# A change to a kernel

A Trainium2 kernel in Tile for eight cores. Each change is traced through the code before it is run; then its result is given, and at the end why.

## The inputs

From the reference program:

~~~python
kernel_name = 'mk_decoder_postln_d1_seqx_r8_6c7853'
~~~

The reference program's inputs, by name, type and shape, before any split over the cores:

~~~text
x: bfloat16 [32, 64, 256]
ctx_512: bfloat16 [32, 64, 64]
L0_attn_Wq: bfloat16 [256, 256]
L0_attn_bq: bfloat16 [256]
L0_attn_Wk: bfloat16 [256, 256]
L0_attn_bk: bfloat16 [256]
L0_attn_Wv: bfloat16 [256, 256]
L0_attn_bv: bfloat16 [256]
L0_attn_Wo: bfloat16 [256, 256]
L0_attn_bo: bfloat16 [256]
L0_attn_alibi_slopes: bfloat16 [16]
L0_ffn_gate_w: bfloat16 [64, 256]
L0_ffn_w_gate_up: bfloat16 [64, 352, 256]
L0_ffn_w_down: bfloat16 [64, 256, 176]
L0_ffn_ws_gate_up: bfloat16 [704, 256]
L0_ffn_ws_down: bfloat16 [256, 352]
~~~

## The kernel

This version passes the check below.

~~~python
import numpy as np
import concourse.bass as bass
from concourse import mybir
from concourse.kernels.custom_comms import mesh
BF = mybir.dt.bfloat16
F16 = mybir.dt.float16
F32 = mybir.dt.float32
ALU = mybir.AluOpType
AF = mybir.ActivationFunctionType
AX = mybir.AxisListType
C = 64
CAP = 64
HC = 48
ORDER = ("a1 b1 k a2 w4 a3 b2 a4 b3 a5 b4 w3 a6 a7 b5 a8 w3 a9 b6 a10 w3 b7 a11 z a12 b8 a13 a14 b9 a15 b10 b11 "
         "a16 b12 w2 b13 a17 b14 b15 a18 w2 b16 a19 b17 s w5 a20 b18 a21 b19 t P b20 b21 R Q S")
W = dict(x=7, w=2, s=3, v=8, k=3)
NEG = -30000.0
def input_shard_spec():
    ax = ("core_a", "core_b", "hbm")
    return {
        "x": (ax, None, None),
        "ctx_512": (ax, None, None),
        "L0_ffn_w_gate_up": (ax, None, None),
        "L0_ffn_w_down": (ax, None, None),
    }
def bc(ap, axis, n):
    u = ap.unsqueeze(axis)
    shape = list(u.shape)
    shape[axis] = n
    return u.broadcast_to(shape)
def np_bf16(a):
    import ml_dtypes
    return np.asarray(a, dtype=np.float32).astype(ml_dtypes.bfloat16)
def kernel(tc, ins, outs):
    nc = tc.nc
    G = [list(range(8))]
    V, S, PL, PE = nc.vector, nc.scalar, nc.gpsimd, nc.tensor
    p = np.arange(128)
    ident_np = np.eye(128)
    tri_np = (p[:, None] < p[None, :]).astype(np.float32)
    causal_np = np.where((p[:, None] % 64) >= np.arange(64)[None, :], 0.0, NEG).astype(np.float16)
    kmask_np = (p[:, None] // 8 % 4 == np.arange(4)[None, :]).astype(np.float32)
    pos = np.tile(np.arange(64), 4)
    posr_np = np.zeros((128, 256))
    posr_np[0], posr_np[1], posr_np[2] = 1.0, pos, -pos
    aug = np.zeros((128, 2, 4, 4, 32), np.float32)
    aug[2, 0, :, :, 17] = 1.0
    aug[1, 1, :, :, 16] = 1.0
    import ml_dtypes
    words = np.concatenate([
        np_bf16(ident_np).view(np.uint16), np_bf16(tri_np).view(np.uint16), causal_np.view(np.uint16),
        np_bf16(posr_np).view(np.uint16), kmask_np.view(np.uint16).reshape(128, 8)], 1)
    ctab = nc.inline_tensor(np.ascontiguousarray(words).view(ml_dtypes.bfloat16), name="ctab")
    rtab = nc.inline_tensor(np_bf16(aug.reshape(128, 1024)), name="rtab")
    sel_np = (np.arange(64)[:, None, None] % 32 == np.arange(8)[None, :, None]) * np.ones((64, 8, 64))
    stab = nc.inline_tensor(np_bf16(sel_np.reshape(64, 512)), name="stab")
    with tc.sbuf_pool(name="sb", bufs=1) as sb, tc.sbuf_pool(name="wk", bufs=2) as wk, \
            tc.psum_pool(name="ps", bufs=6) as ps, tc.psum_pool(name="pa", bufs=1) as pa:
        def T(shape, dt, name, tag=None):
            return sb.tile(shape, dt, name=name, tag=tag or name)
        def PS(shape, dt, name):
            return ps.tile(shape, dt, name=name, tag="ps")
        def zero(eng, ap):
            eng.memset(ap, 0.0)
        xflat = ins["x"][:].rearrange("b s d -> (b s) d")
        dum = T([128, 8], F32, "dum")
        augt = T([128, 2, 4, 128], BF, "augt")
        WqP = T([128, 2, 2, 512], BF, "WqP", tag="QT")
        wsrc = T([128, 512], BF, "wsrc")
        V.memset(wsrc[:].bitcast(F32), 1.0)
        V.memset(dum[:], 0.0)
        def warm(n, out=None):
            if n:
                if out is None:
                    out = PS([128, 512], F32, "wt")[:]
                for _ in range(n):
                    PE.matmul(out, lhsT=wsrc[:, 0:128], rhs=wsrc[:], start=True, stop=True, skip_group_check=True)
        x_tm = T([128, 2, 256], BF, "x_tm")
        nc.scalar.dma_start(out=x_tm[:], in_=xflat.rearrange("(t p) d -> p t d", p=128))
        WT = {n: T([128, 2, 256], BF, n + "T") for n in ("Wq", "Wk", "Wv", "Wo")}
        for n in ("Wq", "Wk", "Wv", "Wo"):
            nc.sync.dma_start_transpose(out=WT[n][:], in_=ins["L0_attn_" + n][:, :])
        ct = T([128, 584], BF, "ct")
        nc.scalar.dma_start(out=ct[:], in_=ctab[:, :])
        ident, tri = ct[:, 0:128], ct[:, 128:256]
        cmt = ct[:, 256:320].bitcast(F16)
        posr = ct[:, 320:576]
        cft = ct[:, 576:584].bitcast(F32)
        nc.scalar.dma_start(out=augt[:].rearrange("p a g c -> p (a g c)"), in_=rtab[:, :])
        S.activation(dum[:, 0:1], dum[:, 1:2], AF.Tanh)
        bia = T([1, 5, 256], BF, "bia")
        for i, n in enumerate(("bq", "bk", "bv", "bo")):
            PL.dma_start(out=bia[:, i, :], in_=ins["L0_attn_" + n][:].rearrange("(o c) -> o c", o=1))
        PL.dma_start(out=bia[:, 4, 0:16], in_=ins["L0_attn_alibi_slopes"][:].rearrange("(o h) -> o h", o=1))
        ctx_dup = T([128, 4, 64], BF, "ctx_dup")
        cb2 = ins["ctx_512"][:].rearrange("b s d -> s b d")
        PL.dma_start(out=ctx_dup[0:64], in_=cb2)
        PL.dma_start(out=ctx_dup[64:128], in_=cb2)
        sel = T([64, 8, 64], BF, "sel")
        PL.dma_start(out=sel[:], in_=stab[:, :].rearrange("p (h k) -> p h k", h=8))
        gT = T([128, 2, 64], BF, "gT")
        nc.sync.dma_start_transpose(out=gT[:], in_=ins["L0_ffn_gate_w"][:, :])
        wsT = T([128, 2, 704], BF, "wsT")
        nc.sync.dma_start_transpose(out=wsT[:], in_=ins["L0_ffn_ws_gate_up"][:, :])
        wgT = T([128, 2, 2816], BF, "wgT")
        nc.sync.dma_start_transpose(out=wgT[:], in_=ins["L0_ffn_w_gate_up"][:].rearrange("e f h -> (e f) h"))
        wd_flat = ins["L0_ffn_w_down"][:].rearrange("e h f -> (e h f)")
        wd_rows = ins["L0_ffn_w_down"][:].rearrange("e h f -> (e h) f")
        wsd = T([128, 3, 256], BF, "wsd")
        for m, c0 in enumerate((0, 128, 224)):
            nc.sync.dma_start_transpose(out=wsd[:, m:m + 1, :], in_=ins["L0_ffn_ws_down"][:, c0:c0 + 128])
        wd1 = T([128, 1, 2048], BF, "wd1")
        nc.sync.dma_start_transpose(out=wd1[:], in_=wd_rows[:, 0:128])
        wd2e = T([64, 2048], BF, "wd2e")
        wd2o = T([128, 1, 2048], BF, "wd2o")
        nc.sync.dma_start_transpose(out=wd2o[:], in_=wd_rows[:, 48:176])
        engs = mybir.EngineType
        with tc.manual_schedule(engines={engs.PE, engs.Activation, engs.DVE, engs.Pool}):
            zero(V, WqP[:].rearrange("p w k c -> p (w k c)").bitcast(F32))
            V_bd = T([128, 4, 8, 34], BF, "V_bd")
            zero(PL, V_bd[:].rearrange("p b m c -> p (b m c)").bitcast(F32))
            bvt = T([128, 2, 256], BF, "bvt")
            zero(PL, bvt[:].rearrange("p a c -> p (a c)").bitcast(F32))
            ctx_bd = T([128, 4, 8, 18], BF, "ctx_bd")
            zero(PL, ctx_bd[:].rearrange("p b m c -> p (b m c)").bitcast(F32))
            for tl, c in ((V_bd, 32), (ctx_bd, 16)):
                PL.memset(tl[0:64, :, :, c:c + 1], 1.0)
                PL.memset(tl[64:128, :, :, c + 1:c + 2], 1.0)
            mhalf = T([128, 2], F32, "mhalf")
            PL.memset(mhalf[:], -0.5)
            onesm = T([128, 128], BF, "onesm")
            PL.memset(onesm[:], 1.0)
            lg = T([128, 2, 66], F32, "lg")
            SENT = -3.0e38
            PL.memset(lg[:, :, 64:66], SENT)
            a16 = lambda i: augt[0:1, i].rearrange("p g (i c) -> p i g c", i=4)
            qkT = [T([128, 4, 256], BF, f"qkT{w}") for w in range(2)]
            xT = T([128, 2, 256], BF, "xT")
            warm(W["x"])
            xTp = PS([128, 2, 256], BF, "xTp")
            for t in range(2):
                for kt in range(2):
                    PE.transpose(xTp[:, kt, t * 128:(t + 1) * 128], x_tm[:, t, kt * 128:(kt + 1) * 128], ident)
            V.tensor_copy(xT[:], xTp[:])
            warm(W["w"])
            for w, n in enumerate(("Wq", "Wk")):
                for kt in range(2):
                    V.tensor_copy(
                        WqP[:, w, kt, :].rearrange("p (g i c) -> p g i c", g=4, i=4)[:, :, :, 0:16],
                        WT[n][:, kt, :].rearrange("p (i g c) -> p g i c", i=4, g=4))
                V.tensor_copy(a16(w)[:, :, :, 0:16], bia[:, w, :].rearrange("p (i g c) -> p i g c", i=4, g=4))
                V.tensor_copy(a16(w)[:, :, :, 16 + w], bia[:, 4, 0:16].rearrange("p (i g) -> p i g", i=4))
            V.tensor_copy(bvt[0:1], bia[:, 2:4, :])
            for w, n in enumerate(("Wq", "Wk")):
                for half in range(2):
                    pq = PS([128, 2, 256], F32, "pq")
                    for gg in range(2):
                        g = half * 2 + gg
                        for kt in range(2):
                            PE.matmul(pq[:, gg, :], lhsT=WqP[:, w, kt, g * 128:(g + 1) * 128], rhs=xT[:, kt, :],
                                      start=(kt == 0), stop=False)
                        PE.matmul(pq[:, gg, :], lhsT=augt[:, w, g, :], rhs=posr, start=False, stop=True)
                    if half == 0:
                        V.tensor_copy(qkT[w][:, 0:2, :], pq[:])
                    else:
                        S.copy(qkT[w][:, 2:4, :], pq[:])
            qT, kT = qkT
            Sb = [PS([128, 2, 4, 64], F32, f"S{i}") for i in range(4)]
            th = T([128, 2, 16, 64], F16, "th", tag="A0")
            for t in range(2):
                for g in range(4):
                    for bb in range(2):
                        b = 2 * t + bb
                        for i in range(4):
                            PE.matmul(Sb[i][bb * 64:bb * 64 + 64, t, g, :],
                                      lhsT=qT[32 * i:32 * i + 18, g, b * 64:(b + 1) * 64],
                                      rhs=kT[32 * i:32 * i + 18, g, b * 64:(b + 1) * 64],
                                      start=True, stop=True, skip_group_check=True)
                if t == 0:
                    warm(W["s"])
                for i in range(4):
                    S.activation(th[:, t, 4 * i:4 * i + 4, :], Sb[i][:, t], AF.Tanh, scale=1.0 / 120.0)
            ctx_rep = T([128, 2, 8, 4, 8], BF, "ctx_rep")
            for t in range(2):
                for bb in range(2):
                    PL.tensor_copy(ctx_rep[bb * 64:bb * 64 + 64, t],
                                   bc(ctx_dup[bb * 64:bb * 64 + 64, 2 * t + bb, :].rearrange("p (g d) -> p g d", g=8), 2, 4))
            PL.tensor_copy(ctx_bd[0:64, :, :, 0:8], ctx_dup[0:64].rearrange("p b (g d) -> p b g d", g=8))
            PL.tensor_copy(ctx_bd[64:128, :, :, 8:16], ctx_dup[64:128].rearrange("p b (g d) -> p b g d", g=8))
            pv = PS([128, 4, 128], F32, "pv")
            for b in range(4):
                for h2 in range(2):
                    for kt in range(2):
                        PE.matmul(pv[h2 * 64:h2 * 64 + 64, b, :], lhsT=xT[:, kt, b * 64:(b + 1) * 64],
                                  rhs=WT["Wv"][:, kt, :].rearrange("p (m h c) -> p m h c", m=8, h=2)[:, :, h2, :],
                                  start=(kt == 0), stop=False, skip_group_check=True)
                    PE.matmul(pv[h2 * 64:h2 * 64 + 64, b, :], lhsT=posr[:, 0:64],
                              rhs=bvt[:, 0, :].rearrange("p (m h c) -> p m h c", m=8, h=2)[:, :, h2, :],
                              start=False, stop=True, skip_group_check=True)
            pvv = pv[:].rearrange("p b (m c) -> p b m c", m=8)
            pc = PS([128, 2, 2, 128], BF, "pc")
            for t in range(2):
                for hh in range(2):
                    PE.transpose(pc[:, t, hh, :], ctx_rep[:, t].rearrange("p g r d -> p (g r d)")[:, hh * 128:(hh + 1) * 128], ident)
            ctxT = T([128, 2, 2, 128], BF, "ctxT")
            S.copy(V_bd[0:64, :, :, 0:16], pvv[0:64])
            S.copy(V_bd[64:128, :, :, 16:32], pvv[64:128])
            S.copy(ctxT[:], pc[:])
            warm(W["v"])
            km = T([128, 2, 2, 4, 128], BF, "km")
            def make_km():
                for h in range(4):
                    S.activation(km[:, :, :, h].rearrange("p t h c -> p (t h) c"),
                                 ctxT[:].rearrange("p t h c -> p (t h) c"), AF.Identity, scale=cft[:, h:h + 1])
            thm = T([128, 2, 16, 64], F16, "thm", tag="A1")
            mf = T([128, 2, 16, 32], F16, "mf")
            mx = T([128, 2, 16], F16, "mx")
            ths = T([128, 2, 16, 64], F16, "ths", tag="A2")
            Pm = T([128, 2, 16, 64], BF, "Pm", tag="A3")
            oTs = T([128, 2, 256], BF, "oTs")
            x1 = T([128, 2, 256], F32, "x1")
            x1b = T([128, 2, 256], BF, "x1b")
            x1T = T([128, 2, 256], BF, "x1T")
            r2 = T([128, 2, 256], F32, "r2")
            x2 = T([128, 2, 256], F32, "x2")
            x2b = T([128, 2, 256], BF, "x2b")
            x2l = T([128, 2, 256], BF, "x2l")
            x2c = T([128, 2, 256], BF, "x2c")
            x2T = T([128, 2, 256], BF, "x2T")
            t8 = T([128, 2, 8], F32, "t8")
            nm = T([128, 2], F32, "nm")
            ex = T([128, 2, 64], F32, "ex")
            Z = T([128, 2], F32, "Z")
            rep = T([128, 2, 66], F32, "rep")
            mask = T([128, 2, 64], BF, "mask")
            PL.memset(t8[:, :, :], SENT)
            Qs = [T([128, 128, 8], BF, f"Q{t}") for t in range(2)]
            for t in range(2):
                PL.memset(Qs[t][:].rearrange("p (e c) s -> p e c s", e=2)[:, :, HC - HC * t:CAP - HC * t], 0.0)
            iot = T([128, 2, C, 8], BF, "iot")
            PL.iota(iot[:], pattern=[[0, 2], [1, C], [0, 8]], base=1, channel_multiplier=0, allow_small_or_imprecise_dtypes=True)
            def ln_stats(r, nm_, t):
                st = T([128, 6], F32, f"{nm_}st{t}")
                mv = T([128, 2], F32, f"{nm_}mv{t}")
                ve = T([128, 1], F32, f"{nm_}ve{t}")
                rstd = T([128, 1], F32, f"{nm_}rstd{t}")
                V.bn_stats(st[:], r)
                V.bn_aggr(mv[:], st[:])
                V.tensor_scalar(ve[:], mv[:, 1:2], 1e-5, None, op0=ALU.add)
                PL.tensor_tensor(rstd[:], ve[:], mhalf[:, 0:1], op=ALU.pow)
                return mv, rstd
            def ln_center(r, st, out):
                V.tensor_scalar(out, r, st[0][:, 0:1], None, op0=ALU.subtract)
            def ln_bias(st, nm_, t):
                neg = T([128, 1], F32, f"{nm_}neg{t}")
                nb = T([128, 1], F32, f"{nm_}nb{t}")
                PL.tensor_scalar(neg[:], st[0][:, 0:1], -1.0, None, op0=ALU.mult)
                PL.tensor_tensor(nb[:], neg[:], st[1][:], op=ALU.mult)
                return nb
            jes = lambda ap: ap.rearrange("p (s j e) -> p j e s", s=8, j=4)
            rank = T([128, 2, 4, 2, 8], BF, "rank")
            base = T([128, 64], BF, "base")
            ov0 = T([128, 64], BF, "ov0")
            lo = (0, CAP - HC)
            nmxs = [T([128, 4, 32], BF, f"nmx{t}") for t in range(2)]
            for t in range(2):
                zero(PL, nmxs[t][:].rearrange("p i c -> p (i c)").bitcast(F32))
            def chain(t):
                V.tensor_tensor(thm[:, t], th[:, t], bc(cmt, 1, 16), op=ALU.add)
                V.tensor_tensor(mf[:, t], thm[:, t, :, 0:32], thm[:, t, :, 32:64], op=ALU.max)
                V.tensor_tensor(mf[:, t, :, 0:16], mf[:, t, :, 0:16], mf[:, t, :, 16:32], op=ALU.max)
                V.tensor_reduce(mx[:, t], mf[:, t, :, 0:16], axis=AX.X, op=ALU.max)
                V.tensor_tensor(ths[:, t], thm[:, t], bc(mx[:, t], 2, 64), op=ALU.subtract)
                S.activation(Pm[:, t], ths[:, t], AF.Exp, scale=30.0)
                yield
                pt = PS([128, 8, 128], BF, "pt")
                for m in range(8):
                    PE.transpose(pt[:, m, :], Pm[:, t, 2 * m:2 * m + 2, :].rearrange("p h k -> p (h k)"), ident)
                PT = wk.tile([128, 8, 128], BF, name="PT", tag="PT")
                V.tensor_copy(PT[:], pt[:])
                yield
                po = PS([128, 8, 34], F32, "po")
                for m in range(8):
                    for bb in range(2):
                        PE.matmul(po[bb * 64:bb * 64 + 64, m, :], lhsT=PT[:, m, bb * 64:bb * 64 + 64],
                                  rhs=V_bd[:, 2 * t + bb, m, :], start=True, stop=True, skip_group_check=True)
                rs = wk.tile([128, 8, 2], F32, name="rs", tag="rs")
                V.reciprocal(rs[:], po[:, :, 32:34])
                ob = wk.tile([128, 256], BF, name="ob", tag="ob")
                V.tensor_tensor(ob[:].rearrange("p (m h d) -> p m h d", m=8, h=2),
                                po[:, :, 0:32].rearrange("p m (h d) -> p m h d", h=2), bc(rs[:], 3, 16), op=ALU.mult)
                yield
                wo = PS([128, 256], F32, "wo")
                PE.matmul(wo[:], lhsT=ident, rhs=x_tm[:, t], start=True, stop=False)
                PE.matmul(wo[:], lhsT=posr[:, 0:128], rhs=bvt[:, 1, :], start=False, stop=False)
                pot = PS([128, 2, 128], BF, "pot")
                for kt in range(2):
                    PE.transpose(pot[:, kt, :], ob[:, kt * 128:(kt + 1) * 128], ident)
                V.tensor_copy(oTs[:, :, t * 128:(t + 1) * 128], pot[:])
                yield
                for kt in range(2):
                    PE.matmul(wo[:], lhsT=oTs[:, kt, t * 128:(t + 1) * 128], rhs=WT["Wo"][:, kt, :],
                              start=False, stop=(kt == 1))
                st = ln_stats(wo[:], "l1", t)
                yield
                ln_center(wo[:], st, x1b[:, t])
                rs1 = T([128, 1], F32, f"rs1{t}")
                PL.tensor_scalar(rs1[:], st[1][:], float(1.0 / np.sqrt(8.0)), None, op0=ALU.mult)
                nb1 = ln_bias(st, "l1", t)
                S.activation(x1[:, t], wo[:], AF.Identity, bias=nb1[:], scale=st[1][:])
                x1Tp = PS([128, 2, 128], BF, "x1Tp")
                for hh in range(2):
                    PE.transpose(x1Tp[:, hh, :], x1b[:, t, hh * 128:(hh + 1) * 128], ident)
                yield
                V.tensor_copy(x1T[:, :, t * 128:(t + 1) * 128], x1Tp[:])
                yield
                nmx = nmxs[t]
                Px = T([128, 32, 64], BF, f"Px{t}", tag=f"Y{t}")
                PXT = T([128, 16, 128], BF, f"PXT{t}", tag=f"Y{2 + t}")
                pss = []
                for i in range(4):
                    if t == 0 and i >= 2:
                        pss.append(pa.tile([128, 2, 4, 64], F32, name=f"pss{i}", tag=f"acc{i - 2}"))
                    else:
                        pss.append(PS([128, 2, 4, 64], F32, "pss"))
                flat = [p_[:].rearrange("p h r k -> p (h r) k") for p_ in pss]
                for hh in range(2):
                    for bb in range(2):
                        for i in range(4):
                            PE.matmul(pss[i][bb * 64:bb * 64 + 64, hh],
                                      lhsT=x1T[32 * i:32 * i + 32, hh, t * 128 + bb * 64:t * 128 + bb * 64 + 64],
                                      rhs=km[32 * i:32 * i + 32, t, hh, :, bb * 64:bb * 64 + 64],
                                      start=(hh == 0), stop=False, skip_group_check=True)
                yield
                for hf in range(2):
                    for i in (2 * hf, 2 * hf + 1):
                        V.tensor_reduce(nmx[:, i, 0:8], flat[i], axis=AX.X, op=ALU.max, negate=True)
                    pnm = PS([64, 128], BF, "pnm")
                    PE.transpose(pnm[:], nmx[:, 2 * hf:2 * hf + 2, :].rearrange("p i c -> p (i c)"), ident)
                    yield
                    nmT = T([64, 128], BF, f"nmT{t}{hf}")
                    V.tensor_copy(nmT[:], pnm[:])
                    for i2 in range(2):
                        PE.matmul(flat[2 * hf + i2], lhsT=nmT[32 * i2:32 * i2 + 8, :],
                                  rhs=sel[32 * i2:32 * i2 + 8], start=False, stop=True, skip_group_check=True)
                    for i in (2 * hf, 2 * hf + 1):
                        S.activation(Px[:, i * 8:i * 8 + 8], flat[i], AF.Exp, scale=rs1[:])
                    yield
                pts = []
                for hf in range(2):
                    if hf == 0:
                        pt = PS([128, 8, 128], BF, "ptx")
                    else:
                        pt = pa.tile([128, 8, 128], BF, name="ptx", tag=f"acc{t}")
                    pts.append(pt)
                    for m in range(8):
                        PE.transpose(pt[:, m, :], Px[:, 16 * hf + 2 * m:16 * hf + 2 * m + 2, :].rearrange("p h k -> p (h k)"), ident)
                    yield
                V.tensor_copy(PXT[:, 0:8], pts[0][:])
                S.copy(PXT[:, 8:16], pts[1][:])
                yield
                pox = PS([128, 16, 18], F32, "pox")
                for m in range(16):
                    i, hh, rp = m // 4, m // 2 % 2, m % 2
                    for bb in range(2):
                        PE.matmul(pox[bb * 64:bb * 64 + 64, hh * 8 + i * 2 + rp, :], lhsT=PXT[:, m, bb * 64:bb * 64 + 64],
                                  rhs=ctx_bd[:, 2 * t + bb, hh * 4 + i, :], start=True, stop=True, skip_group_check=True)
                yield
                rx = wk.tile([128, 16, 2], F32, name="rx", tag="rx")
                V.reciprocal(rx[:], pox[:, :, 16:18])
                xo = wk.tile([128, 256], F32, name="xo", tag="xo")
                V.tensor_tensor(xo[:].rearrange("p (m h d) -> p m h d", m=16, h=2),
                                pox[:, :, 0:16].rearrange("p m (h d) -> p m h d", h=2), bc(rx[:], 3, 8), op=ALU.mult)
                V.tensor_tensor(r2[:, t], xo[:], x1[:, t], op=ALU.add)
                st = ln_stats(r2[:, t], "l2", t)
                yield
                ln_center(r2[:, t], st, x2c[:, t])
                x2Tp = PS([128, 2, 128], BF, "x2Tp")
                for hh in range(2):
                    PE.transpose(x2Tp[:, hh, :], x2c[:, t, hh * 128:(hh + 1) * 128], ident)
                yield
                x2cT = wk.tile([128, 2, 128], BF, name="x2cT", tag="x2cT")
                V.tensor_copy(x2cT[:], x2Tp[:])
                plg = PS([128, 64], F32, "plg")
                for hh in range(2):
                    PE.matmul(plg[:], lhsT=x2cT[:, hh, :], rhs=gT[:, hh, :], start=(hh == 0), stop=(hh == 1))
                S.copy(lg[:, t, 0:64], plg[:])
                V.tensor_scalar(x2b[:, t], r2[:, t], st[0][:, 0:1], st[1][:], op0=ALU.subtract, op1=ALU.mult)
                nb2 = ln_bias(st, "l2", t)
                S.activation(x2[:, t], r2[:, t], AF.Identity, bias=nb2[:], scale=st[1][:])
                yield
                t8r = T([128, 8], F32, f"t8r{t}")
                V.max(t8r[:], plg[:])
                V.tensor_copy(t8[:, t, 0:6], t8r[:, 0:6])
                V.match_replace(rep[:, t, :], in_to_replace=t8[:, t, :], in_values=lg[:, t, :], imm_value=3.0e38)
                V.tensor_scalar(mask[:, t], rep[:, t, 0:64], 3.0e38, None, op0=ALU.is_equal)
                prk = PS([128, 64], F32, "prk")
                PE.matmul(prk[:], lhsT=tri, rhs=mask[:, t, :], start=True, stop=(t == 0))
                if t == 1:
                    PE.matmul(prk[:], lhsT=ident, rhs=base[:], start=False, stop=True)
                V.scalar_tensor_tensor(nm[:, t:t + 1], t8r[:, 0:1], -1.0, st[1][:], op0=ALU.mult, op1=ALU.mult)
                S.activation(ex[:, t, :], lg[:, t, 0:64], AF.Exp, bias=nm[:, t:t + 1], scale=st[1][:], accum_out=Z[:, t:t + 1])
                yield
                V.scalar_tensor_tensor(rank[:, t], jes(prk[:]), 1.0, jes(mask[:, t]), op0=ALU.add, op1=ALU.mult)
                if t == 0:
                    pn0 = PS([128, 64], F32, "pn0")
                    PE.matmul(pn0[:], lhsT=onesm[:, :], rhs=mask[:, 0, :], start=True, stop=True)
                    V.tensor_scalar(base[:], pn0[:], float(CAP - HC), float(HC), op0=ALU.max, op1=ALU.min)
                    V.tensor_scalar(ov0[:], pn0[:], float(-HC), 0.0, op0=ALU.add, op1=ALU.max)
                yield
            P = T([128, 2, 4, 2, C, 8], BF, "P")
            def make_p(t, j, rk, c0=None, n=HC):
                c0 = lo[t] if c0 is None else c0
                V.tensor_tensor(P[:, t, j, :, c0:c0 + n], iot[:, :, c0:c0 + n], bc(rk[:, t, j], 2, n), op=ALU.is_equal)
            pgs = {}
            def shared_up(t):
                xp = PS([128, 2, 128], BF, "x2bTp")
                for hh in range(2):
                    PE.transpose(xp[:, hh, :], x2b[:, t, hh * 128:(hh + 1) * 128], ident)
                S.copy(x2T[:, :, t * 128:(t + 1) * 128], xp[:])
                for m, c0 in enumerate((0, 128, 224)):
                    if t == 0:
                        pgs[m] = PS([128, 2, 256], F32, "pgs")
                    for gu in range(2):
                        for hh in range(2):
                            PE.matmul(pgs[m][:, gu, t * 128:(t + 1) * 128], lhsT=wsT[:, hh, gu * 352 + c0:gu * 352 + c0 + 128],
                                      rhs=x2T[:, hh, t * 128:(t + 1) * 128], start=(hh == 0), stop=(hh == 1))
            chains = [chain(0), chain(1)]
            def step(t):
                next(chains[t], None)
            def zeros():
                zero(PL, wd2o[64:80, 0, :].bitcast(F32))
                nc.sync.dma_start(out=wd2e[:], in_=wd2o[64:128, 0, :])
                zero(PL, wsd[0:32, 2, :].bitcast(F32))
            side = {"k": make_km, "z": zeros, "s": lambda: shared_up(0), "t": lambda: shared_up(1),
                    "P": lambda: make_p(0, 0, rank), "Q": lambda: make_p(0, 1, rank), "R": lambda: make_p(1, 0, rank), "S": lambda: make_p(1, 1, rank)}
            for c in ORDER.split():
                if c[0] in "ab":
                    step("ab".index(c[0]))
                elif c[0] == "w":
                    warm(int(c[1:]))
                else:
                    side[c]()
            warm(W["k"])
            for t in range(2):
                for _ in chains[t]:
                    raise AssertionError("chain not finished")
            S.activation(dum[:, 2:3], ex[:, 1, 0:1], AF.Silu)
            em = T([128, 2, 64], F32, "em")
            SS = T([128, 2], F32, "SS")
            den = T([128, 2], F32, "den")
            wgt = T([128, 2, 4, 2, 8], BF, "wgt")
            cnt = T([1, 64], BF, "cnt")
            def count():
                pcn = PS([128, 64], F32, "pcn")
                PE.matmul(pcn[:], lhsT=onesm[:, :], rhs=mask[:, 1, :], start=True, stop=False)
                PE.matmul(pcn[:], lhsT=ident, rhs=base[:], start=False, stop=True)
                V.tensor_scalar(cnt[:], pcn[0:1, :], float(-CAP), 0.0, op0=ALU.add, op1=ALU.max)
                V.tensor_tensor(cnt[:], cnt[:], ov0[0:1, :], op=ALU.add)
            cnts = T([1, 8, 64], BF, "cnts")
            mxc = T([1, 1], F32, "mxc")
            mxi = T([1, 1], mybir.dt.int32, "mxi")
            xsend = [T([128, 8, 2, 128], BF, f"xsend{j}", tag=f"XS{j}") for j in range(4)]
            xrecv = [T([128, 8, 2, 128], BF, f"xrecv{j}", tag=f"A{j}") for j in range(4)]
            ysend = [T([128, 8, 256], BF, f"ysend{j}", tag=f"XS{j}") for j in range(4)]
            yrecv = [T([128, 8, 256], BF, f"yrecv{j}", tag=f"Y{j}") for j in range(4)]
            sact = T([128, 3, 256], BF, "sact")
            QT = T([128, 2, 4, 8, 128], BF, "QT")
            acc = {}
            def send(j, rhs, spare=False, mine=()):
                for hf in range(2):
                    for hh in range(2):
                        if spare and hh == 1:
                            pd = pa.tile([128, 4, 128], F32, name="pd", tag=f"acc{hf}")
                        else:
                            pd = PS([128, 4, 128], F32, "pd")
                        for t in range(2):
                            cols, win = rhs(t, hf)
                            PE.matmul(win(pd[:]), lhsT=x2b[:, t, hh * 128:(hh + 1) * 128], rhs=cols,
                                      start=(t == 0), stop=(t == 1), skip_group_check=True)
                        if (hf, hh) in mine:
                            V.tensor_copy(xsend[j][:, hf * 4:hf * 4 + 4, hh, :], pd[:])
                        else:
                            S.copy(xsend[j][:, hf * 4:hf * 4 + 4, hh, :], pd[:])
                mesh.tile_mesh_alltoall_device(tc, xrecv[j][:].rearrange("p r h c -> p r (h c)"),
                                               xsend[j][:].rearrange("p r h c -> p r (h c)"),
                                               "R p S f -> S p R f", replica_groups=G, stream=f"x{j}")
            def dispatch(j, spare=False, mine=((0, 0),), full=False):
                def rhs(t, hf):
                    c0, n = (0, C) if full else (lo[t], HC)
                    return (P[:, t, j].rearrange("p e c s -> p s e c")[:, hf * 4:hf * 4 + 4, :, c0:c0 + n],
                            lambda pd: pd.rearrange("p s (e c) -> p s e c", e=2)[:, :, :, c0:c0 + n])
                send(j, rhs, spare, mine)
            def shared_act():
                for m in range(3):
                    ssil = wk.tile([128, 256], BF, name="ssil", tag="ob")
                    S.activation(ssil[:], pgs[m][:, 0, :], AF.Silu)
                    V.tensor_tensor(sact[:, m, :], pgs[m][:, 1, :], ssil[:], op=ALU.mult)
            def shared_down():
                for t in range(2):
                    acc[t] = pa.tile([128, 256], F32, name=f"acc{t}", tag=f"acc{t}")
                    for m in range(3):
                        PE.matmul(acc[t][:], lhsT=sact[:, m, t * 128:(t + 1) * 128], rhs=wsd[:, m, :], start=(m == 0), stop=False,
                                  skip_group_check=True)
                    for r in (x2b, x2l):
                        PE.matmul(acc[t][:], lhsT=ident, rhs=r[:, t], start=False, stop=False, skip_group_check=True)
            def make_q(j, c0=None, n=HC):
                for t in range(2):
                    c = lo[t] if c0 is None else c0
                    V.tensor_tensor(Qs[t][:].rearrange("p (e c) s -> p e c s", e=2)[:, :, c:c + n], P[:, t, j, :, c:c + n],
                                    bc(wgt[:, t, j], 2, n), op=ALU.mult)
            def make_qt(j):
                for t in range(2):
                    pq = PS([128, 8, 128], BF, "pqt")
                    for R in range(8):
                        PE.transpose(pq[:, R, :], Qs[t][:, :, R], ident)
                    S.copy(QT[:, t, j], pq[:])
            def combine(t, j, last=False):
                for R in range(8):
                    PE.matmul(acc[t][:], lhsT=QT[:, t, j, R, :], rhs=yrecv[j][:, R, :], start=False,
                              stop=(last and R == 7), skip_group_check=True)
            acts = {j: {} for j in range(4)}
            def glu(gu, tag):
                sg = wk.tile(list(gu[0].shape), BF, name="sg", tag="sg")
                a = wk.tile(list(gu[0].shape), BF, name=tag, tag=tag)
                S.activation(sg[:], gu[0][:], AF.Silu)
                V.tensor_tensor(a[:], gu[1][:], sg[:], op=ALU.mult)
                return a
            def up_rem(j):
                gu = []
                for k in range(2):
                    pg = PS([128, 2, 4, C], F32, f"pr{k}")
                    for hh in range(2):
                        for e2 in range(2):
                            for par in range(2):
                                c0 = (2 * j + e2) * 352 + k * 176 + 112
                                PE.matmul(pg[par * 64:par * 64 + 64, e2], lhsT=wgT[:, hh, c0:c0 + 64],
                                          rhs=xrecv[j][:, par::2, hh, e2 * 64:(e2 + 1) * 64],
                                          start=(hh == 0 and e2 == 0), stop=(hh == 1), skip_group_check=True)
                    gu.append(pg)
                acts[j]["r"] = glu(gu, "a2")
            def up_main(j):
                for e2 in range(2):
                    e = 2 * j + e2
                    gu = []
                    for k in range(2):
                        pg = PS([128, 8, C], F32, f"pg{k}")
                        for hh in range(2):
                            PE.matmul(pg[:], lhsT=wgT[:, hh, e * 352 + k * 176:e * 352 + k * 176 + 128],
                                      rhs=xrecv[j][:, :, hh, e2 * 64:(e2 + 1) * 64], start=(hh == 0), stop=(hh == 1))
                        gu.append(pg)
                    acts[j][e2] = glu(gu, f"a1{e2}")
            def down(j):
                banks = {}
                for hf in range(2):
                    for par in range(2):
                        py = banks[hf, par] = PS([128, 2, 256], F32, "py")
                        for k in range(2):
                            for e2 in range(2):
                                e = 2 * j + e2
                                PE.matmul(py[e2 * 64:e2 * 64 + 64, k, :], lhsT=acts[j][e2][:, 4 * hf + 2 * k + par, :],
                                          rhs=wd1[:, 0, e * 256:(e + 1) * 256], start=(k == 0), stop=False, skip_group_check=True)
                for hf in range(2):
                    for k in range(2):
                        for e2 in range(2):
                            for par in range(2):
                                e = 2 * j + e2
                                w2 = wd2e[:, e * 256:(e + 1) * 256] if par == 0 else wd2o[64:128, 0, e * 256:(e + 1) * 256]
                                PE.matmul(banks[hf, par][e2 * 64:e2 * 64 + 64, k, :],
                                          lhsT=acts[j]["r"][par * 64:par * 64 + 64, e2, 2 * hf + k, :], rhs=w2,
                                          start=False, stop=(k == 1), skip_group_check=True)
                    for par in range(2):
                        dst = ysend[j][:, 4 * hf + par:4 * hf + par + 3:2, :]
                        if par == 0:
                            V.tensor_copy(dst, banks[hf, par][:])
                        else:
                            S.copy(dst, banks[hf, par][:])
                mesh.tile_mesh_alltoall_device(tc, yrecv[j][:], ysend[j][:], "R p S f -> S p R f", replica_groups=G, stream=f"y{j}")
            o = outs[0][:].rearrange("b s d -> (b s) d").rearrange("(r t p) d -> t p r d", p=128, t=2)
            of = T([128, 2, 256], BF, "of")
            every = [T([128, 8, 256], BF, f"every{t}") for t in range(2)]
            def finish(t, cc, sems):
                st = ln_stats(acc[t][:], "l3", t)
                xc = wk.tile([128, 256], F32, name="xc", tag="xo")
                ln_center(acc[t][:], st, xc[:])
                V.tensor_scalar(of[:, t], xc[:], st[1][:], None, op0=ALU.mult)
                for p0, n, sem in sems:
                    inc = cc.remote_dma_broadcast_einops(every[t][p0:p0 + n], of[p0:p0 + n, t], remote_sem=sem,
                                                         repeat="R p f -> S p R f")
                    cc.wait_inc(sem, inc, acquire=[every[t][p0:p0 + n]])
                    (nc.sync if p0 == 0 else nc.scalar).dma_start(out=o[t][p0:p0 + n], in_=every[t][p0:p0 + n])
            def output():
                return tc.collective(replica_groups=G, shared_outs=[every[0][:], every[1][:]], sems=3, stream="o")
            for t in range(2):
                PL.tensor_tensor(x2l[:, t], x2[:, t], x2b[:, t], op=ALU.subtract)
            dispatch(0, True)
            make_p(0, 2, rank)
            make_p(1, 2, rank)
            dispatch(1, True, ((0, 0), (1, 0)))
            make_p(0, 3, rank)
            make_p(1, 3, rank)
            dispatch(2, True)
            V.tensor_tensor(em[:], ex[:], mask[:], op=ALU.mult)
            V.tensor_reduce(SS[:], em[:], axis=AX.X, op=ALU.add)
            V.scalar_tensor_tensor(den[:], Z[:], 1e-20, SS[:], op0=ALU.mult, op1=ALU.add)
            V.reciprocal(den[:], den[:])
            for t in range(2):
                V.tensor_scalar(wgt[:, t], jes(em[:, t]), den[:, t:t + 1], None, op0=ALU.mult)
            dispatch(3, True, ((0, 0), (1, 0)))
            count()
            make_q(0)
            mesh.tile_mesh_allgather_device(tc, cnts[:], cnt[:], "R p f -> S p R f", replica_groups=G, stream="n")
            shared_act()
            up_rem(0)
            up_main(0)
            shared_down()
            up_rem(1)
            up_main(1)
            make_qt(0)
            make_q(1)
            down(0)
            up_rem(2)
            up_main(2)
            make_qt(1)
            make_q(2)
            down(1)
            up_rem(3)
            up_main(3)
            down(2)
            make_qt(2)
            make_q(3)
            V.tensor_reduce(mxc[:], cnts[:].rearrange("p r e -> p (r e)"), axis=AX.X, op=ALU.max)
            V.tensor_copy(mxi[:], mxc[:])
            down(3)
            make_qt(3)
            with output() as cc:
                for t, sems in ((0, ((0, 128, cc.sems[0]),)), (1, ((0, 64, cc.sems[1]), (64, 64, cc.sems[2])))):
                    for j in range(4):
                        combine(t, j, j == 3)
                    finish(t, cc, sems)
            load = nc.values_load(mxi[0:1, 0:1], min_val=0, max_val=256)
            rank2 = T([128, 2, 4, 2, 8], BF, "rank2")
            left = T([128, 2, 4, 2, 8], BF, "left")
            flat = lambda ap: ap.rearrange("p j e s -> p (j e s)")
            def fresh(n, js):
                for j in js:
                    xsend[j] = T([128, 8, 2, 128], BF, f"xs{n}{j}", tag=f"XS{j}")
                    xrecv[j] = T([128, 8, 2, 128], BF, f"xr{n}{j}", tag=f"A{j}")
            def fresh_y(n, j):
                ysend[j] = T([128, 8, 256], BF, f"ys{n}{j}", tag=f"XS{j}")
                yrecv[j] = T([128, 8, 256], BF, f"yr{n}{j}", tag=f"Y{j}")
            def again():
                with output() as cc:
                    for t in range(2):
                        finish(t, cc, ((0, 128, cc.sems[t]),))
            def compact():
                V.tensor_scalar(flat(left[:, 0]), flat(rank[:, 0]), float(-HC), None, op0=ALU.add)
                V.tensor_scalar(flat(rank2[:, 1]), flat(rank[:, 1]), float(CAP), None, op0=ALU.is_gt)
                V.scalar_tensor_tensor(left[:, 1], rank[:, 1], float(-CAP), jes(ov0[:]), op0=ALU.add, op1=ALU.add)
                V.tensor_tensor(flat(left[:, 1]), flat(left[:, 1]), flat(rank2[:, 1]), op=ALU.mult)
                fresh("c", (0,))
                Pc = [P[:, t, 0].rearrange("p a c s -> p (a c) s").rearrange("p (e c) s -> p e c s", e=8) for t in range(2)]
                view = lambda j: P[:, 0, j].rearrange("p a c s -> p (a c s)")
                az = [view(1 + g).rearrange("p (e r h c) -> p e r h c", e=4, r=8, h=1, c=32) for g in range(2)]
                azr = view(3).rearrange("p (j r c) -> p j r c", j=4, r=8)
                PL.memset(P[:, 0, 1:4].rearrange("p j a c s -> p (j a c s)"), 0.0)
                es = lambda ap: ap.rearrange("p j e s -> p (j e) s")
                for t in range(2):
                    V.tensor_tensor(Pc[t], bc(iot[:, 0, 0:16], 1, 8), bc(es(left[:, t]), 2, 16), op=ALU.is_equal)
                    V.tensor_tensor(Qs[t][:].rearrange("p (e c) s -> p e c s", e=8), Pc[t], bc(es(wgt[:, t]), 2, 16), op=ALU.mult)
                def rhs(t, hf):
                    return (Pc[t].rearrange("p e c s -> p s e c")[:, hf * 4:hf * 4 + 4],
                            lambda pd: pd.rearrange("p s (e c) -> p s e c", e=8))
                send(0, rhs, False, ((0, 0), (1, 1)))
                make_qt(0)
                xe = lambda hh, e: xrecv[0][:, :, hh, e * 16:(e + 1) * 16]
                for g in range(2):
                    gu = []
                    for k in range(2):
                        pg = PS([128, 4, 8, 16], F32, f"pg{k}")
                        for q in range(4):
                            e = 4 * g + q
                            c0 = e * 352 + k * 176
                            for hh in range(2):
                                PE.matmul(pg[:, q], lhsT=wgT[:, hh, c0:c0 + 128], rhs=xe(hh, e), start=(hh == 0), stop=(hh == 1))
                        gu.append(pg)
                    sg = wk.tile([128, 4, 8, 16], BF, name="sg", tag="sg")
                    S.activation(sg[:], gu[0][:], AF.Silu)
                    for e2 in range(2):
                        V.tensor_tensor(az[g][:, e2::2, :, 0, e2 * 16:(e2 + 1) * 16], gu[1][:, e2::2], sg[:, e2::2], op=ALU.mult)
                gu = []
                for k in range(2):
                    pg = PS([128, 4, 8, 16], F32, f"pr{k}")
                    for j in range(4):
                        for hh in range(2):
                            for e2 in range(2):
                                c0 = (2 * j + e2) * 352 + k * 176 + 112
                                PE.matmul(pg[e2 * 64:e2 * 64 + 64, j], lhsT=wgT[:, hh, c0:c0 + 64], rhs=xe(hh, 2 * j + e2),
                                          start=(hh == 0), stop=(hh == 1), skip_group_check=True)
                    gu.append(pg)
                sg = wk.tile([128, 4, 8, 16], BF, name="sg", tag="sg")
                S.activation(sg[:], gu[0][:], AF.Silu)
                for e2 in range(2):
                    r = slice(e2 * 64, e2 * 64 + 64)
                    V.tensor_tensor(azr[r, :, :, e2 * 16:(e2 + 1) * 16], gu[1][r], sg[r], op=ALU.mult)
                fresh_y("c", 0)
                for R2 in range(4):
                    py = PS([128, 2, 256], F32, "py")
                    for k in range(2):
                        R = 2 * R2 + k
                        for e2 in range(2):
                            for j in range(4):
                                e = 2 * j + e2
                                PE.matmul(py[32 * j:32 * j + 32, k], lhsT=az[e // 4][:, e % 4, R, 0, :],
                                          rhs=wd1[:, 0, e * 256:(e + 1) * 256], start=(k == 0 and e2 == 0), stop=False,
                                          tile_position=(0, 32 * j), skip_group_check=True)
                        for e2 in range(2):
                            for j in range(4):
                                e = 2 * j + e2
                                w2 = wd2e[:, e * 256:(e + 1) * 256] if e2 == 0 else wd2o[64:128, 0, e * 256:(e + 1) * 256]
                                PE.matmul(py[32 * j:32 * j + 32, k], lhsT=azr[e2 * 64:e2 * 64 + 64, j, R, :], rhs=w2,
                                          start=False, stop=(k == 1 and e2 == 1),
                                          tile_position=(64 * e2, 32 * j), skip_group_check=True)
                    V.tensor_copy(ysend[0][:, 2 * R2:2 * R2 + 2, :], py[:])
                mesh.tile_mesh_alltoall_device(tc, yrecv[0][:], ysend[0][:], "R p S f -> S p R f", replica_groups=G, stream="y0")
                for t in range(2):
                    combine(t, 0, True)
                again()
            def extra(n):
                V.tensor_scalar(rank2[:].rearrange("p t j e s -> p (t j e s)"), left[:].rearrange("p t j e s -> p (t j e s)"),
                                -float(16 + CAP * n), None, op0=ALU.add)
                fresh(n, range(4))
                for j in range(4):
                    for t in range(2):
                        make_p(t, j, rank2, 0, C)
                    dispatch(j, full=True)
                for j in range(4):
                    make_q(j, 0, C)
                    make_qt(j)
                    up_rem(j)
                    up_main(j)
                    fresh_y(n, j)
                    down(j)
                for t in range(2):
                    for j in range(4):
                        combine(t, j, j == 3)
                again()
                if 16 + (n + 1) * CAP < 256 - CAP:
                    with tc.If(load > 16 + (n + 1) * CAP):
                        extra(n + 1)
            with tc.If(load > 0):
                compact()
                with tc.If(load > 16):
                    extra(0)
~~~

## The check

Each version is built for the chip and then run in the instruction-level simulator with its race detector on. The run must end, and the outputs must be finite and agree with the reference within bounds. A version can fail by a data race, a semaphore race, a deadlock, NaN or inf, wrong values, a read of memory that it has not written, or a refusal by the build. The simulator fills memory that was never written with NaN and refuses most reads of bytes that still belong to an earlier tile. Tile gives a tile its slot at its first write; tiles of one tag take their slots in the order in which the code first writes them, while other ready work may be reordered; a deadlock over slots is found when the kernel is built.

## Change 1, to the kernel above

~~~diff
--- before.py
+++ after.py
@@ -10,7 +10,7 @@
 AX = mybir.AxisListType
 C = 64
 CAP = 64
-HC = 48
+HC = 32
 ORDER = ("a1 b1 k a2 w4 a3 b2 a4 b3 a5 b4 w3 a6 a7 b5 a8 w3 a9 b6 a10 w3 b7 a11 z a12 b8 a13 a14 b9 a15 b10 b11 "
          "a16 b12 w2 b13 a17 b14 b15 a18 w2 b16 a19 b17 s w5 a20 b18 a21 b19 t P b20 b21 R Q S")
 W = dict(x=7, w=2, s=3, v=8, k=3)
@@ -728,7 +728,7 @@
                 again()
             def extra(n):
                 V.tensor_scalar(rank2[:].rearrange("p t j e s -> p (t j e s)"), left[:].rearrange("p t j e s -> p (t j e s)"),
-                                -float(16 + CAP * n), None, op0=ALU.add)
+                                -float(16 + C * n), None, op0=ALU.add)
                 fresh(n, range(4))
                 for j in range(4):
                     for t in range(2):
@@ -745,8 +745,8 @@
                     for j in range(4):
                         combine(t, j, j == 3)
                 again()
-                if 16 + (n + 1) * CAP < 256 - CAP:
-                    with tc.If(load > 16 + (n + 1) * CAP):
+                if 16 + (n + 1) * C < 256 - CAP:
+                    with tc.If(load > 16 + (n + 1) * C):
                         extra(n + 1)
             with tc.If(load > 0):
                 compact()
~~~

### Trace

1. The diff in order.
   - Hunk 1: `HC = 48` becomes 32. It reaches the `Qs` memset, `lo`, `base`, `ov0`, the defaults `n=HC` of `make_p` and `make_q`, the window in `dispatch`, and `left[:, 0]` in `compact`.
   - Hunk 2: the offset in `extra` becomes `-float(16 + C * n)`.
   - Hunk 3: the Python bound and the `tc.If` threshold use C. No tag, tile shape or semaphore is altered.

2. Hunks 2 and 3 by number. `C = 64` and `CAP = 64`, so the offsets stay 16, 80, 144. The bound runs 80 < 192, 144 < 192, 208 < 192, so three `extra` bodies are built as before. The emitted program does not move here.

3. Do the windows still tile the slots? `lo = (0, CAP - HC)` is (0, 32). Half 0 takes columns 0..31 and half 1 columns 32..63. Before, they were 0..47 and 16..63 with an overlap. They now meet at 32, with no gap.

4. Do ranks match those windows? `rank` for t=0 is prefix+1, so 1, 2, up to n0. `iot` has base 1, so column c holds c+1, and columns 0..31 match ranks 1..32. `base` becomes min(max(n0, 32), 32) = 32 for every n0. For t=1, `prk` adds `base`, so ranks begin at 33, which is column 32. The last window column, 63, matches rank 64. With n0 = 12 and n1 = 12, tokens occupy columns 0..11 and 32..43; the remaining columns carry zeros from `is_equal`. Placement is consistent.

5. Is all of `pd` written in `send`? The t=0 matmul has `start=True` and writes 4 x 2 x 32 = 256 columns of the 512. The t=1 matmul has `start=False` and writes the other 256. The Trainium skill's PSUM page states that the first matmul clears the written bits over the whole 2 KiB bank and that a later one overwrites where the bit is clear. So the t=1 half overwrites rather than adding to a stale bank. All 512 columns are defined before `S.copy` or `V.tensor_copy` reads them. The four-dimension operand keeps its form, with 32 instead of 48 as the innermost count.

6. Is any part of `P` or `Qs` read unwritten? `make_p` writes `lo[t]:lo[t]+32`, and `dispatch` and `make_q` read exactly that. `make_qt` reads all of `Qs[t]`. The memset covers `HC - HC*t : CAP - HC*t`: t=0 gives 32:64, and t=1 gives 0:32. `make_q` writes 0:32 and 32:64 respectively. The union is 0..63 for both halves, on every j, since the zeroed part is never overwritten in the main pass. Closed by those bounds.

7. Could overflow be lost, as half 0 now holds 32 instead of up to 48? Take n0 = 40, n1 = 35. `ov0` = 8. `cnt` = max(35 + 32 - 64, 0) + 8 = 3 + 8 = 11. `left[:, 0]` = rank - 32 gives 1..8 for ranks 33..40. Unselected tokens give -32. For t=1, ranks 65..67 pass `is_gt` 64 and give 1..3 plus 8, so 9..11. The two halves have distinct slots up to 11, below the 16 that `compact` serves. `load` is 11, so the block runs.

8. Larger overflow: the extreme is n0 = n1 = 128, leaving 96 + 96 = 192. Slots served are 16 + 3 x 64 = 208. The old extreme was 80 + 112 = 192 too. All integers stay within 256 and are exact in bf16.

9. In the overflow block, who writes `P` and `Qs`? `compact` writes `Pc` and `Qs` over 8 x 16 = 128 columns, and memsets `P[:, 0, 1:4]` before using it as `az` and `azr`. `extra` calls `make_p` and `make_q` with `0, C`, and `dispatch(full=True)` reads 0..63. None depends on the narrower window. The branch uses `mxc`, the maximum over the gathered `cnts` of all cores, so the eight cores take the same branch for the exchanges. Whether the drawn inputs reach it is not printed; narrower windows make it likelier.

10. Operand legality: `iot[:, :, c0:c0 + n]`, `P` and the broadcast `rk` are each [128, 2, 32, 8], SBUF bf16 on VectorE. Offsets 0 and 32 x 8 x 2 = 512 bytes are element-aligned. No space growth occurs.

11. Weighing: the riskiest new access is `make_qt` reading all of `Qs`, closed by the memset 32:64 / 0:32; next is the non-overlapping `pd` accumulation, closed by the cleared written bits. Overflow accounting closes by numbers. What remains is the chance that the overflow branch now runs on these inputs with a weakness not seen in the traced lines. The forecast is a pass.

Verdict before the run: it passes the check (chance of passing: 86 in 100).

### Result

The version failed with a data race.

~~~text
concourse.bass_interp.WorkerRaceCondition: Worker process crashed during simulation: 1 (exit code 1), 2 (exit code 1), 3 (exit code 1), 4 (exit code 1), 5 (exit code 1), 6 (exit code 1), 7 (exit code 1), 8 (exit code 1)
Worker 1 raised bass_rust.PsumBankConflict: PSUM bank conflict (core 0): PE WRITE(py_1751) and the earlier PE WRITE(py_1751) both use PSUM bank 5, partitions 0-31, and nothing orders them: the earlier instruction is PE instruction #1804 and engine PE is only synchronized with PE instructions through #1786. PSUM collision: two Tensor Engine matmuls from different row tiles (stationary operands at SBUF partitions 0 and 64, tiling mode 64x32) write the same PSUM bank quadrant (partitions 0-31 and 0-31) without ordering. The PE array runs different row tiles of one tiling mode concurrently; on trn [cut]
Prior Instruction I-1760 :  PE Matmult out=[dt.float32@py_1751_set:[[512, 32], [1, 256]]] in=[dt.bfloat16@wd2e_149_set:[[2048, 64], [1, 256]], dt.bfloat16@P_399_set+3072:[[8192, 64], [1, 32]]] start_tensor_calc=False stop_tensor_calc=False tile_size=(64, 32) tile_position=(0, 0) ldweights=False  layer=timed_kernel
Current Instruction I-1764 :  PE Matmult out=[dt.float32@py_1751_set:[[512, 32], [1, 256]]] in=[dt.bfloat16@wd2o_150_set+131328:[[2048, 64], [1, 256]], dt.bfloat16@P_399_set+527360:[[8192, 64], [1, 32]]] start_tensor_calc=False stop_tensor_calc=False tile_size=(64, 32) tile_position=(64, 0) ldweights=False  layer=timed_kernel
Prior Instruction Traceback:
File "kernel.py", line 752, in kernel
compact()
File "kernel.py", line 721, in compact
PE.matmul(py[32 * j:32 * j + 32, k], lhsT=azr[e2 * 64:e2 * 64 + 64, j, R, :], rhs=w2,
~~~

## Trying a fix

The message sets #1804 (I-1760), which reads `wd2e` at tile position (0, 0), against I-1764, which reads `wd2o` at (64, 0). Both write `py_1751`, bank 5, partitions 0-31. In `compact`, `e2` picks the row tile, and both values accumulate into one `py`; every `j` repeats this in its quadrant. Queue order does not order different row tiles of one tiling mode, and no semaphore stands between them. `HC = 32` set this off: an expert with more than 32 rows in t=0 makes `load > 0`, so code dormant in the passing run executes. The repair must give each row tile its own bank, as `down` does with `banks[hf, par]`. The zero columns of `az` and `azr` keep the two experts' output rows disjoint, so adding the banks after evacuation loses nothing.

~~~diff
--- before.py
+++ after.py
@@ -706,5 +706,5 @@
                 fresh_y("c", 0)
                 for R2 in range(4):
-                    py = PS([128, 2, 256], F32, "py")
+                    pys = [PS([128, 2, 256], F32, "py") for _ in range(2)]
                     for k in range(2):
                         R = 2 * R2 + k
@@ -712,15 +712,19 @@
                             for j in range(4):
                                 e = 2 * j + e2
-                                PE.matmul(py[32 * j:32 * j + 32, k], lhsT=az[e // 4][:, e % 4, R, 0, :],
-                                          rhs=wd1[:, 0, e * 256:(e + 1) * 256], start=(k == 0 and e2 == 0), stop=False,
+                                PE.matmul(pys[e2][32 * j:32 * j + 32, k], lhsT=az[e // 4][:, e % 4, R, 0, :],
+                                          rhs=wd1[:, 0, e * 256:(e + 1) * 256], start=(k == 0), stop=False,
                                           tile_position=(0, 32 * j), skip_group_check=True)
+                    for k in range(2):
+                        R = 2 * R2 + k
                         for e2 in range(2):
                             for j in range(4):
                                 e = 2 * j + e2
                                 w2 = wd2e[:, e * 256:(e + 1) * 256] if e2 == 0 else wd2o[64:128, 0, e * 256:(e + 1) * 256]
-                                PE.matmul(py[32 * j:32 * j + 32, k], lhsT=azr[e2 * 64:e2 * 64 + 64, j, R, :], rhs=w2,
-                                          start=False, stop=(k == 1 and e2 == 1),
+                                PE.matmul(pys[e2][32 * j:32 * j + 32, k], lhsT=azr[e2 * 64:e2 * 64 + 64, j, R, :], rhs=w2,
+                                          start=False, stop=(k == 1),
                                           tile_position=(64 * e2, 32 * j), skip_group_check=True)
-                    V.tensor_copy(ysend[0][:, 2 * R2:2 * R2 + 2, :], py[:])
+                    yd = ysend[0][:, 2 * R2:2 * R2 + 2, :]
+                    V.tensor_copy(yd, pys[0][:])
+                    V.tensor_tensor(yd, yd, pys[1][:], op=ALU.add)
                 mesh.tile_mesh_alltoall_device(tc, yrecv[0][:], ysend[0][:], "R p S f -> S p R f", replica_groups=G, stream="y0")
                 for t in range(2):
~~~

Bank `pys[0]` now sees only row tile 0 and `pys[1]` only row tile 64 among the 64-row matmuls. The 128-row ones all come first, as in `down`. Two tiles of six slots are live per `R2`, and the add takes one PSUM input. In each output row one addend is zero, so the bf16 sum is exact. The remaining risk is a second fault in `compact`, `again` or `extra`, which the first message may have hidden. Chance of passing: 80 in 100.

The patched version passed the check.

The pass bears out the cause: each row tile now has its own bank, which cures the fault and adds one PSUM tile and one VectorE add per `R2`. It does not show how many `extra` bodies ran, and the patched version was not run on a chip. The messages do not show which half passed 32 rows: more than 32 in t=0 or more than 32 in t=1 each makes `load` positive, since `base` is 32. Nor is a bank per row tile the only possible repair, as "must" suggests: a wait that orders the writes of one row tile after those of the other would also remove the collision.

## Why change 1 failed

Two TensorE writes from different row tiles of one tiling mode into one bank and quadrant can run at once and collide, and queue order does not separate them: the skill's PSUM page gives this rule. There it was measured as error 1004 or silently wrong sums. The lines in `compact` predate change 1. Only the guard `with tc.If(load > 0)` protected them: with `HC = 48`, an expert with at most 48 tokens in each half made `cnt` positive only when n0 + n1 passed 64.

The trace in hindsight. Step 9 stopped short. Its "None depends on the narrower window" is true of the writes of `P` and `Qs` that it lists, and the cores do branch together, but it did not trace the matmuls of `compact`, although it noted that narrower windows make the branch likelier. Step 11 then ranked `make_qt` and the `pd` accumulation as the main risks, left "a weakness not seen in the traced lines" as a remainder and forecast a pass, which was false.

Step 7 had worked an assumed case with `load` = 11 and said "the block runs", so the branch had to be taken as live. The printed `tile_position=(64 * e2, 32 * j)` beside the output `py[32 * j:32 * j + 32, k]`, which lacks `e2`, shows two row tiles in one quadrant. In `down`, the bank is chosen by `par`, the same index that chooses the row tile, and the patched version brings that pairing to `compact` with `pys[e2]`.

Step 8 is right that the old and new maximum are both 192. Step 5 omits that `start=True` clears only the quadrants written, but `pd` spans all 128 partitions, so its finding stands.

To carry over. When a changed constant makes a runtime branch easier to enter, trace the branch body as new code, including the row tile and output quadrant of every matmul that writes to a PSUM bank, whether or not it accumulates.
